# A change to a kernel

A Trainium2 kernel in raw Bass. Each change is traced through the code before it is run; then its result is given, and at the end why.

## The inputs

The reference program's inputs, by name, type and shape:

~~~text
L0_attn_x: float32 [8, 1024, 128]
L0_attn_ln_w: float32 [128]
L0_attn_ln_b: float32 [128]
L0_attn_in_proj_w: float32 [128, 800]
L0_attn_conv_w: float32 [512, 4]
L0_attn_conv_b: float32 [512]
L0_attn_dt_bias: float32 [32]
L0_attn_A_log: float32 [32]
L0_attn_D_skip: float32 [32]
L0_attn_rms_w: float32 [256]
L0_attn_out_proj_w: float32 [256, 128]
L0_attn_mlp_w1: float32 [128, 512]
L0_attn_mlp_b1: float32 [512]
L0_attn_mlp_w2: float32 [512, 128]
L0_attn_mlp_b2: float32 [128]
L0_ffn_Wr: float32 [128, 8]
L0_ffn_br: float32 [8]
L0_ffn_W1: float32 [8, 128, 512]
L0_ffn_b1: float32 [8, 512]
L0_ffn_W2: float32 [8, 512, 128]
L0_ffn_b2: float32 [8, 128]
~~~

## The kernel

This version passes the check below. Parts that the changes do not touch are left out, as marked.

~~~python
from contextlib import ExitStack
import concourse.bass as bass
from concourse import mybir
F32 = mybir.dt.float32
BF16 = mybir.dt.bfloat16
I32 = mybir.dt.int32
U32 = mybir.dt.uint32
ALU = mybir.AluOpType
ACT = mybir.ActivationFunctionType
AX = mybir.AxisListType
P = 128
SEQS, LEN, D = 8, 1024, 128
# ... lines 13 to 15 left out
HEADS, HD, INNER, STATE = 32, 8, 256, 128
TAPS = 4
HALO = TAPS - 1
# ... lines 19 to 35 left out
def need(eng, sem, t, back=0):
    value = t + 1 - back
    if not isinstance(value, int) or value > 0:
        eng.wait_ge(sem, value)
carrier = [None]
def need_apart(eng, sem, t, back=0):
    need(eng, sem, t, back)
    if not isinstance(t, int):
        eng.sem_inc(carrier[0], 1)
def skewed(eng, steps, unroll, head, stages):
    def at(i, which):
        for lag, stage in stages:
            t = i - lag
            if which is None:
                if 0 <= t < steps:
                    stage(t, t % unroll)
            else:
                stage(t, (which - lag) % unroll)
# ... lines 54 to 60 left out
def build(nc, x, ln_w, ln_b, in_proj_w, conv_w, conv_b, dt_bias, A_log, D_skip, rms_w, out_proj_w,
# ... lines 62 to 65 left out
    with ExitStack() as ctx:
        ctx.enter_context(nc.allow_non_contiguous_dma(reason="columns of a few hundred biases, one element a partition"))
# ... lines 68 to 71 left out
        def sem(name):
            s = nc.alloc_semaphore(name=name)
            stage_sems.append(s)
            return s
# ... lines 76 to 95 left out
        tap_w = sb("tap_w", [P, 4, TAPS])
# ... lines 97 to 125 left out
        with ExitStack() as st:
            st.callback(stage_over)
            def sbt(name, shape, dt=F32):
                return st.enter_context(nc.sbuf_tensor(name, shape, dt))
# ... lines 130 to 154 left out
            s_x = [sem(f"n_x{g}") for g in range(STEPS)]
            (loaded, s_first, s_zrow, s_mask, s_ident, s_ones, s_masks, s_eps, s_stat, s_agg, s_root, s_sc, s_sh, s_hna, s_hc, s_hnp,
             s_turn, s_aff, s_halo, s_raw, s_raws, s_back, s_rawr, s_min, s_exp, s_ln, s_a, s_neg, s_dt, s_da, s_pc, s_post, s_pre,
             s_pg, s_gap, s_fin, s_all, s_fold) = (
                 sem("n_" + n) for n in (
# ... lines 160 to 171 left out
            def _(sp):
                for g in range(STEPS):
                    sp.dma_start(xall[:, group(g), :], x_v[g]).then_inc(s_x[g], 16)
                loads = [(wo[:, :, :], out_proj_w.rearrange("(c p) d -> p c d", p=P)),
                         (rmsw[:, :], rms_w.rearrange("(c p) -> p c", p=P)),
                         (w_in[:, :], in_proj_w[:, INNER:INNER + CONV]),
                         (tap_w[:, :, :], conv_w.rearrange("(m p) k -> p m k", p=P)),
# ... lines 179 to 254 left out
            def _(pe):
# ... lines 256 to 272 left out
                def back(q):
                    need(pe, s_raws, q)
                    need(pe, s_rawr, q, 1)
                    by_tile = pX[:, :].rearrange("p (c j h) -> p j c h", c=4, h=HEADS)
                    for j in range(4):
                        i = pe.transpose(by_tile[:, j], raws[:, q % 2, P * j:P * (j + 1)], ident[:, :])
# ... lines 279 to 327 left out
            def _(a):
# ... lines 329 to 338 left out
                def root(g):
                    need(a, s_agg, g)
                    a.activation(sd2[:, group(g)], mv[:, group(g), 1], ACT.Sqrt, bias=eps2[:, 0:1], scale=1.0 + EPS).then_inc(s_root, 1)
                def apply(g):
                    need(a, s_sh, g)
                    need(a, s_turn, g, 2)
                    for b in range(ONACT):
                        t = SEQS * g + b
                        i = a.activation(hn[:, g % 2, b, :], xall[:, t, :], ACT.Identity, bias=shift2[:, t:t + 1], scale=scale2[:, t:t + 1])
                    i.then_inc(s_hna, 1)
                def affine(g):
                    need(a, s_turn, g)
                    for h in range(2):
                        t = SEQS * g + 4 * h
                        i = a.activation(xT[:, t:t + 4, HALO:XBLK], pT[g % 2][:, h, :].rearrange("p (t c) -> p t c", c=P),
                                         ACT.Identity, bias=lnb[:, 0:1], scale=lnw[:, 0:1])
                    i.then_inc(s_aff, 1)
                def kept(q):
                    need(a, s_raw, q)
                    need(a, s_back, q, 2)
                    a.activation(raws[:, q % 2, :], pR[:, :], ACT.Copy).then_inc(s_raws, 1)
# ... lines 360 to 365 left out
                def powers(q):
                    need(a, s_pc, q)
                    a.activation(flat(pre, q), pC[q], ACT.Exp, scale=-1.0).then_inc(s_pre, 1)
# ... lines 369 to 399 left out
            def _(v):
                def statistics(g):
                    v.wait_ge(s_x[g], 16)
                    for b in range(SEQS):
                        i = v.bn_stats(stats[:, SEQS * g + b, :], xall[:, SEQS * g + b, :])
                    i.then_inc(s_stat, 1)
                def moments(g):
                    need(v, s_stat, g)
                    for b in range(SEQS):
                        i = v.bn_aggr(mv[:, SEQS * g + b, :], stats[:, SEQS * g + b, :])
                    i.then_inc(s_agg, 1)
                def invert(g):
                    need(v, s_root, g)
                    v.reciprocal(scale2[:, group(g)], sd2[:, group(g)]).then_inc(s_sc, 1)
                def shift(g):
                    need(v, s_sc, g)
                    need(v, s_agg, g)
                    v.scalar_tensor_tensor(out=shift2[:, group(g)], in0=mv[:, group(g), 0], scalar=-1.0, in1=scale2[:, group(g)],
                                           op0=ALU.mult, op1=ALU.mult).then_inc(s_sh, 1)
                def biased(q):
                    need(v, s_back, q)
                    v.tensor_tensor(dt[:, QT * q:QT * (q + 1), :], pX[:, :].rearrange("p (b h) -> p b h", h=HEADS),
                                    dtb[:, :].unsqueeze(1).broadcast_to([P, QT, HEADS]), ALU.add).then_inc(s_rawr, 1)
                def lesser(q):
                    need(v, s_rawr, q)
                    v.scalar_tensor_tensor(out=flat(work, q), in0=flat(dt, q), scalar=-1.0, in1=flat(dt, q),
                                           op0=ALU.mult, op1=ALU.min).then_inc(s_min, 1)
                def decay(q):
                    need(v, s_ln, q)
                    v.scalar_tensor_tensor(out=flat(dt, q), in0=flat(dt, q), scalar=0.0, in1=flat(work, q),
                                           op0=ALU.max, op1=ALU.add).then_inc(s_dt, 1)
                    need(v, s_dt, q)
                    v.tensor_tensor(da[:, QT * q:QT * (q + 1), :], dt[:, QT * q:QT * (q + 1), :],
                                    aneg[:, :].unsqueeze(1).broadcast_to([P, QT, HEADS]), ALU.mult).then_inc(s_da, 1)
                def weighted(q):
                    need(v, s_pre, q)
                    v.tensor_tensor(flat(pre, q), flat(pre, q), flat(dt, q), ALU.mult).then_inc(s_fin, 1)
                for g in range(STEPS):
                    statistics(g)
                    if g >= 1:
                        invert(g - 1)
                    moments(g)
                    if g >= 1:
                        shift(g - 1)
                    if g == 6:
                        v.wait_ge(s_first, 16 * FIRST)
                        biased(0)
                    if g == 7:
                        lesser(0)
                invert(STEPS - 1)
                shift(STEPS - 1)
                biased(1)
                lesser(1)
                v.tensor_copy(mean[:, :], mv[:, :, 0]).then_inc(s_all, 1)
                need(v, s_root, STEPS)
                v.reciprocal(rstd[:, :], sd1[:, :]).then_inc(s_all, 1)
                v.wait_ge(s_a, 1)
                v.tensor_scalar(aneg[:, :], expa[:, :], -1.0, None, ALU.mult).then_inc(s_neg, 1)
                biased(2)
                lesser(2)
                v.wait_ge(loaded, 16 * LOADS)
                for c in range(2):
                    v.tensor_scalar(w_out[:, c, :], wo[:, c, :], rmsw[:, c:c + 1], None, ALU.mult).then_inc(s_fold, 1)
                v.wait_ge(s_neg, 1)
                biased(3)
                lesser(3)
                for q in range(QUARTERS):
                    decay(q)
                for q in range(QUARTERS):
                    weighted(q)
        with ExitStack() as st:
            st.callback(stage_over)
            G2 = 2
            PAIRS = TILES // G2
            W = G2 * P
            WI = G2 * INNER
            BACK = SEQS // G2
            def sbt(name, shape, dt=F32):
                return st.enter_context(nc.sbuf_tensor(name, shape, dt))
            def pst(name, shape=[P, 512]):
# ... lines 480 to 485 stand in the diff
            xa = sbt("s_xa", [P, 3, WI])
            dx = sbt("s_dx", [P, 4, WI])
            gm = sbt("s_gm", [P, 3, W])
            state = sbt("s_state", [P, SEQS, INNER])
            sa = sbt("s_sa", [P, 3, WI])
            sB = sbt("s_sb", [P, 2, WI])
            y1 = sbt("s_y1", [P, 2, WI])
            y2 = sbt("s_y2", [P, WI])
            zs = sbt("s_zs", [P, 2, WI])
            yg = sbt("s_yg", [P, 2, WI])
            sq = sbt("s_sq", [P, G2, INNER])
            yt = sbt("s_yt", [P, 2, WI])
            extremes = sbt("s_extremes", [P, 8])
            extreme = sbt("s_extreme", [P, 2])
            farther = sbt("s_farther", [P, 1])
            inverse = sbt("s_inverse", [P, 1])
            farthest = sbt("s_farthest", [P, 1])
            pU = [pst("s_pU0"), pst("s_pU1")]
            pS = [pst("s_pSa"), pst("s_pSb")]
            pTr, pG, pY, pO = (pst("s_" + n) for n in ("pTr", "pG", "pY", "pO"))
            (s_z0, s_ptx, s_ptb, s_xt, s_bt, s_bs, s_cs, s_pg, s_gm, s_xa, s_dx, s_ps, s_sa, s_ua, s_sb, s_st, s_py, s_y1,
             s_y2, s_pz, s_zs, s_yg, s_sq, s_pyt, s_yt, s_po, s_o) = (sem("s_" + n) for n in (
                 "zero", "ptx", "ptb", "xt", "bt", "bs", "cs", "pg", "gm", "xa", "dx", "ps", "sa", "ua", "sb", "st", "py", "y1",
# ... lines 509 to 514 stand in the diff
            def staged(stages):
                for i in range(PAIRS + max(lag for lag, _ in stages)):
                    for lag, stage in stages:
                        if 0 <= i - lag < PAIRS:
                            stage(i - lag)
            def heads(ap):
                return ap.rearrange("p (h c) -> p h c", c=HD)
            def spread(f, p):
                return f[:, G2 * p:G2 * (p + 1), :].rearrange("p t h -> p (t h)").unsqueeze(2).broadcast_to([P, G2 * HEADS, HD])
            def columns(m):
                return pU[m % 2][:, 0:G2 * XBLK].rearrange("p (t c) -> p t c", c=XBLK)
            def by_tile(ap):
                return ap.rearrange("p (t c) -> p t c", t=G2)
            def mine(p):
                q = G2 * (p % BACK)
                return state[:, q:q + G2, :].rearrange("p t c -> p (t c)")
            @block.sync
            def _(sp):
                sp.dma_start(x_first[:, :, :], x.rearrange("b (s p) d -> s p b d", p=P)[0]).then_inc(s_xf, 16)
            @block.gpsimd
            def _(g):
                def carry_a(p):
                    need(g, s_py, p, 3)
                    need(g, s_ua, p, 3)
                    need(g, s_st, p, BACK)
                    g.tensor_tensor(heads(sa[:, p % 3, :]), heads(mine(p)), spread(gapA, p), ALU.mult).then_inc(s_sa, 1)
                def scale(p):
                    need(g, s_xt, p)
                    need(g, s_py, p, 3)
                    g.tensor_tensor(heads(xa[:, p % 3, :]), heads(xt[:, p % 2, :]), spread(pre, p), ALU.mult).then_inc(s_xa, 1)
                def skip(p):
                    need(g, s_y2, p, 4)
                    g.tensor_tensor(dx[:, p % 4, :].rearrange("p (t h c) -> p t h c", t=G2, c=HD),
                                    xt[:, p % 2, :].rearrange("p (t h c) -> p t h c", t=G2, c=HD),
                                    dskip[:, :].unsqueeze(1).unsqueeze(3).broadcast_to([P, G2, HEADS, HD]), ALU.mult).then_inc(s_dx, 1)
                def gated(p):
                    need(g, s_y1, p)
                    need(g, s_dx, p)
                    need(g, s_yg, p, 1)
                    g.tensor_tensor(y2[:, :], y1[:, p % 2, :], dx[:, p % 4, :], ALU.add).then_inc(s_y2, 1)
                    need(g, s_y2, p)
                    need(g, s_zs, p)
                    need(g, s_sq, G2 * p + 1, 2 * G2)
                    need(g, s_pyt, p, 2)
                    g.tensor_tensor(yg[:, p % 2, :], y2[:, :], zs[:, p % 2, :], ALU.mult).then_inc(s_yg, 1)
                g.tensor_tensor(mr[:, :], mean[:, :], rstd[:, :], ALU.mult).then_inc(s_mr, 1)
# ... lines 561 to 567 stand in the diff
                    def stage(p):
                        if m < 2:
                            need(pe, s_tap[3][m + 2], p, 1)
                        else:
                            need(pe, s_tap[3][m - 2], p)
                        pe.matmul(pU[m % 2][:, 0:G2 * XBLK], w_in[:, P * m:P * (m + 1)],
                                  xT[:, G2 * p:G2 * (p + 1), :].rearrange("p t c -> p (t c)"), start=True, stop=True).then_inc(s_u[m], 1)
                    return stage
                def turn_x(p):
                    need(pe, s_bt, p, 1)
                    need(pe, s_tap[3][0], p)
                    need(pe, s_tap[3][1], p)
                    for t in range(G2):
                        for m in range(2):
                            i = pe.transpose(pTr[:, INNER * t + P * m:INNER * t + P * (m + 1)], cv[:, p % 2, m, P * t:P * (t + 1)], ident[:, :])
                    i.then_inc(s_ptx, 1)
                def turn_b(p):
                    need(pe, s_xt, p)
                    need(pe, s_tap[3][2], p)
                    for t in range(G2):
                        i = pe.transpose(pTr[:, P * t:P * (t + 1)], cv[:, p % 2, 2, P * t:P * (t + 1)], ident[:, :])
                    i.then_inc(s_ptb, 1)
                def gram(p):
                    need(pe, s_bs, p)
                    need(pe, s_cs, p)
                    need(pe, s_zs, p, 2)
                    for t in range(G2):
                        r = slice(P * t, P * (t + 1))
                        i = pe.matmul(pG[:, r], bs[:, p % 2, r], cs[:, p % 3, r], start=True, stop=True)
                    i.then_inc(s_pg, 1)
                def project_z(p):
                    need(pe, s_gm, p + 1 if p + 1 < PAIRS else p)
                    for t in range(G2):
                        i = pe.matmul(pG[:, INNER * t:INNER * (t + 1)], xT[:, G2 * p + t, HALO:XBLK], w_z[:, :], start=True, stop=True)
                    i.then_inc(s_pz, 1)
                def states(p):
                    need(pe, s_bt, p)
                    need(pe, s_xa, p)
                    need(pe, s_st, p, 1)
                    for t in range(G2):
                        for c in range(2):
                            r = slice(CHUNK * c, CHUNK * (c + 1))
                            i = pe.matmul(pS[c][:, INNER * t:INNER * (t + 1)], bt[r, p % 2, P * t:P * (t + 1)],
                                          xa[r, p % 3, INNER * t:INNER * (t + 1)], start=True, stop=True)
                    i.then_inc(s_ps, 1)
                def outputs(p):
                    need(pe, s_gm, p)
                    need(pe, s_y1, p, 1)
                    for t in range(G2):
                        n = slice(INNER * t, INNER * (t + 1))
                        pe.matmul(pY[:, n], gm[:, p % 3, P * t:P * (t + 1)], xa[:, p % 3, n], start=(t == 0), stop=False,
                                  skip_group_check=True)
                    need(pe, s_sa, p)
                    need(pe, s_sb, p)
                    for t in range(G2):
                        n = slice(INNER * t, INNER * (t + 1))
                        for c, carried in enumerate((sa[:, p % 3, n], sB[:, p % 2, n])):
                            r = slice(CHUNK * c, CHUNK * (c + 1))
                            i = pe.matmul(pY[r, n], cs[:, p % 3, P * t + CHUNK * c:P * t + CHUNK * (c + 1)], carried, start=False, stop=True,
                                          skip_group_check=True)
                    i.then_inc(s_py, 1)
                def turn_out(p):
                    need(pe, s_yg, p)
                    need(pe, s_o, p, 1)
                    for c in range(2 * G2):
                        i = pe.transpose(pO[:, P * c:P * (c + 1)], yg[:, p % 2, P * c:P * (c + 1)], ident[:, :])
                    i.then_inc(s_pyt, 1)
                def out_project(p):
                    need(pe, s_yt, p)
                    for t in range(G2):
                        for c in range(2):
                            r = INNER * t + P * c
                            i = pe.matmul(pO[:, P * t:P * (t + 1)], yt[:, p % 2, r:r + P], w_out[:, c, :], start=(c == 0), stop=(c == 1))
                    i.then_inc(s_po, 1)
                staged([(0, project(0)), (0, project(1)), (3, outputs), (1, gram), (1, turn_x), (0, project(2)), (0, project(3)),
                        (2, states), (1, turn_b), (4, turn_out), (2, project_z), (4, out_project)])
                pe.wait_ge(s_all, 1)
                need(pe, s_bt, PAIRS - 1)
                pe.transpose(pTr[0:1, 0:P], farther[:, :], ident[:, :]).then_inc(s_row, 1)
            @block.scalar
            def _(a):
                def first_tap(m):
                    def stage(p):
                        if m < 2:
                            need(a, s_ptx, p, 2)
                        elif m == 2:
                            need(a, s_ptb, p, 2)
                            need(a, s_bs, p, 2)
                        else:
                            need(a, s_cs, p, 2)
                        need(a, s_u[m], p)
# ... lines 659 to 664 stand in the diff
                    a.activation(bs[:, p % 2, :], cv[:, p % 2, 2, :], ACT.Silu).then_inc(s_bs, 1)
                def silu_c(p):
                    need(a, s_tap[3][3], p)
                    need(a, s_py, p, 3)
                    a.activation(cs[:, p % 3, :], cv[:, p % 2, 3, :], ACT.Silu).then_inc(s_cs, 1)
                def silu_x(p):
                    need(a, s_ptx, p)
                    need(a, s_xa, p, 2)
                    need(a, s_dx, p, 2)
                    a.activation(xt[:, p % 2, :], pTr[:, 0:WI], ACT.Silu).then_inc(s_xt, 1)
                def silu_bt(p):
                    need(a, s_ptb, p)
                    need(a, s_ps, p, 2)
                    a.activation(bt[:, p % 2, :], pTr[:, 0:W], ACT.Silu).then_inc(s_bt, 1)
                def silu_z(p):
                    need(a, s_pz, p)
                    need(a, s_yg, p, 2)
                    a.activation(zs[:, p % 2, :], pG[:, 0:WI], ACT.Silu).then_inc(s_zs, 1)
                def turned(p):
                    need(a, s_pyt, p)
                    need(a, s_po, p, 2)
                    a.activation(yt[:, p % 2, :], pO[:, 0:WI], ACT.Copy).then_inc(s_yt, 1)
                def squares(p):
                    for t in range(G2):
                        need(a, s_sq, G2 * p + t, G2)
                        a.activation(sq[:, t, :], yg[:, p % 2, INNER * t:INNER * (t + 1)], ACT.Square,
                                     accum_out=ssq[:, G2 * p + t:G2 * p + t + 1]).then_inc(s_sq, 1)
                def projected(p):
                    need(a, s_po, p)
                    if p == 0:
                        a.wait_ge(spilled, 32)
                    a.activation(proj[:, G2 * p:G2 * (p + 1), :].rearrange("p t d -> p (t d)"), pO[:, 0:W], ACT.Copy).then_inc(s_o, 1)
                def residual_first(p):
                    q = p - PAIRS + FRONT
                    if q < 0:
                        return
                    if q == 0:
                        a.wait_ge(s_xf, 16)
                        a.wait_ge(s_mm, 1)
                    for i in range(2):
# ... lines 705 to 717 stand in the diff
                                                       op0=ALU.mult, op1=ALU.add).then_inc(s_tap[tap][m], 1)
                    return stage
                def mask(p):
                    need(v, s_pg, p)
                    need(v, s_py, p, 3)
                    v.tensor_tensor(by_tile(gm[:, p % 3, :]), by_tile(pG[:, 0:W]), causal[:, :].unsqueeze(1).broadcast_to([P, G2, P]),
                                    ALU.mult).then_inc(s_gm, 1)
                def add_a(p):
                    need(v, s_ps, p)
                    need(v, s_sa, p)
                    v.tensor_tensor(pS[0][:, 0:WI], sa[:, p % 3, :], pS[0][:, 0:WI], ALU.add).then_inc(s_ua, 1)
                def carry_b(p):
                    need(v, s_ua, p)
                    need(v, s_py, p, 2)
                    v.tensor_tensor(heads(sB[:, p % 2, :]), heads(pS[0][:, 0:WI]), spread(gapB, p), ALU.mult).then_inc(s_sb, 1)
                def add_b(p):
                    need(v, s_sb, p)
                    v.tensor_tensor(mine(p), sB[:, p % 2, :], pS[1][:, 0:WI], ALU.add).then_inc(s_st, 1)
                def scaled(p):
                    need(v, s_py, p)
                    need(v, s_y2, p, 2)
                    v.tensor_tensor(heads(y1[:, p % 2, :]), heads(pY[:, 0:WI]), spread(post, p), ALU.mult).then_inc(s_y1, 1)
                def extremes_of(p):
                    if 4 <= p < 12:
                        k = p - 4
                        part = post[:, TILES // 4 * (k // 2):TILES // 4 * (k // 2 + 1), :].rearrange("p t h -> p (t h)")
                        v.tensor_reduce(extremes[:, 4 * (k % 2) + k // 2:4 * (k % 2) + k // 2 + 1], part, AX.X,
                                        ALU.min if k % 2 else ALU.max).then_inc(s_far, 1)
                    if p == 14:
                        v.wait_ge(s_far, 8)
                        v.tensor_reduce(extreme[:, 0:1], extremes[:, 0:4], AX.X, ALU.max).then_inc(s_ext, 1)
                        v.tensor_reduce(extreme[:, 1:2], extremes[:, 4:8], AX.X, ALU.min).then_inc(s_ext, 1)
                    if p == 15:
                        v.wait_ge(s_ext, 2)
                        v.reciprocal(inverse[:, :], extreme[:, 1:2]).then_inc(s_inv, 1)
                    if p == 16:
                        v.wait_ge(s_inv, 1)
                        v.tensor_tensor(farther[:, :], inverse[:, :], extreme[:, 0:1], ALU.max).then_inc(s_all, 1)
                v.memset(state[:, :, :], 0.0).then_inc(s_z0, 1)
                v.wait_ge(s_z0, 1)
                staged([(0, extremes_of), (0, taps(0)), (1, mask), (3, scaled), (0, taps(2)), (2, add_a), (2, carry_b), (2, add_b)])
                v.wait_ge(s_row, 1)
                v.tensor_reduce(farthest[0:1, :], pTr[0:1, 0:P], AX.X, ALU.max).then_inc(s_all, 1)
                v.wait_ge(s_all, 2)
                v.tensor_scalar(steep[0:1, :], farthest[0:1, :], STEEP, None, ALU.is_gt).then_inc(s_all, 1)
        is_steep = nc.values_load(steep[0:1, 0:1], min_val=0, max_val=1,
                                  skip_runtime_bounds_check_because="a comparison wrote it")
        with nc.If(is_steep > 0):
            with ExitStack() as st:
                st.callback(stage_over)
                def sbt(name, shape, dt=F32):
                    return st.enter_context(nc.sbuf_tensor(name, shape, dt))
                def pst(name, shape=[P, 512]):
                    return st.enter_context(nc.psum_tensor(name, shape, F32))
                dts, das = pre, post
                upto = sbt("g_upto", [P, P])
                after = sbt("g_after", [P, P])
                cv = sbt("g_cv", [P, 4, P])
                xs, bs, cs, bt, ud, ed, wt = (sbt("g_" + n, [P, P]) for n in ("xs", "bs", "cs", "bt", "ud", "ed", "wt"))
                gram_ = sbt("g_gram", [P, P])
                xt, zs, xd, xr, dx, y0, y1, y2, yg, sq, yt = (sbt("g_" + n, [P, INNER]) for n in (
                    "xt", "zs", "xd", "xr", "dx", "y0", "y1", "y2", "yg", "sq", "yt"))
                da_t, e_upto, e_after, e_all = (sbt("g_" + n, [P, HEADS]) for n in ("da", "eupto", "eafter", "eall"))
                state = sbt("g_state", [P, SEQS, INNER])
                decayed = sbt("g_decayed", [P, INNER])
                pU = [pst("g_pU0"), pst("g_pU1")]
                pTr, pG, pD, pY, pS, pO = (pst("g_" + n) for n in ("pTr", "pG", "pD", "pY", "pS", "pO"))
                (s_masks, s_const, s_done, s_u, s_tap, s_xs, s_b, s_c, s_z, s_pz, s_ptr, s_xt, s_bt, s_da, s_sums, s_exp, s_pg,
                 s_g, s_xd, s_xr, s_dx, s_ud, s_pd, s_ed, s_w, s_py, s_pi, s_ps, s_dec, s_ya, s_yb, s_yc, s_yg, s_pyt, s_yt,
                 s_po) = (sem("g_" + n) for n in (
                     "masks", "const", "done", "u", "tap", "xs", "b", "c", "z", "pz", "ptr", "xt", "bt", "da", "sums", "exp", "pg",
                     "g", "xd", "xr", "dx", "ud", "pd", "ed", "w", "py", "pi", "ps", "dec", "ya", "yb", "yc", "yg", "pyt", "yt",
                     "po"))
                s_dts = sem("g_dts")
                block = st.enter_context(nc.Block())
                def flat1(ap):
                    return ap.rearrange("p a c -> p (a c)")
                def heads(ap):
                    return ap.rearrange("p (h c) -> p h c", c=HD)
                def over_channels(f):
# ... lines 798 to 815 left out
                def _(pe):
                    pe.wait_ge(s_masks, 4)
                    with pe.Fori(0, TILES) as t:
# ... lines 819 to 823 left out
                        i.then_inc(s_u, 1)
                        need(pe, s_xs, t)
                        pe.matmul(pG[:, P:P + INNER], xs[:, :], w_z[:, :], start=True, stop=True).then_inc(s_pz, 1)
                        pe.wait_ge(s_tap, 4 * t + 4)
                        for m in range(3):
                            i = pe.transpose(pTr[:, P * m:P * (m + 1)], cv[:, m, :], ident[:, :])
# ... lines 830 to 861 left out
                def _(a):
                    with a.Fori(0, TILES) as t:
                        need(a, s_u, t)
                        for m in range(4):
                            i = a.activation(cv[:, m, :], pU[m // 2][:, XBLK * (m % 2):XBLK * (m % 2) + P], ACT.Identity,
                                             bias=tap_b[:, m:m + 1], scale=tap_w[:, m, 0:1])
                        i.then_inc(s_tap, 1)
# ... lines 869 to 873 left out
                        a.activation(bs[:, :], cv[:, 2, :], ACT.Silu).then_inc(s_b, 1)
                        a.activation(cs[:, :], cv[:, 3, :], ACT.Silu).then_inc(s_c, 1)
# ... lines 876 to 884 left out
                        a.activation(yt[:, :], pO[:, 0:2 * P], ACT.Copy).then_inc(s_yt, 1)
                        a.activation(sq[:, :], yg[:, :], ACT.Square, accum_out=ssq[:, bass.ds(t, 1)]).then_inc(s_done, 1)
                        need(a, s_po, t)
                        a.activation(at_tile(proj, t), pO[:, 2 * P:3 * P], ACT.Copy).then_inc(s_done, 1)
                @block.vector
                def _(v):
# ... lines 891 to 895 left out
                    with v.Fori(0, TILES) as t:
                        need(v, s_u, t)
                        v.tensor_copy(xs[:, :], xT[:, bass.ds(t, 1), HALO:XBLK].rearrange("p a c -> p (a c)")).then_inc(s_xs, 1)
                        v.tensor_copy(da_t[:, :], at_tile(das, t)).then_inc(s_da, 1)
                        for tap in range(1, TAPS):
                            v.wait_ge(s_tap, 4 * t + tap)
                            for m in range(4):
                                c0 = XBLK * (m % 2) + tap
                                i = v.scalar_tensor_tensor(out=cv[:, m, :], in0=pU[m // 2][:, c0:c0 + P], scalar=tap_w[:, m, tap:tap + 1],
                                                           in1=cv[:, m, :], op0=ALU.mult, op1=ALU.add)
                            i.then_inc(s_tap, 1)
# ... lines 907 to 933 left out
        with ExitStack() as st:
# ... lines 935 to 937 left out
            def sbt(name, shape, dt=F32):
                return st.enter_context(nc.sbuf_tensor(name, shape, dt))
# ... lines 940 to 958 left out
            s_x = [sem(f"m_x{k}") for k in range(2)]
            (s_r, s_res, s_h0, s_h0b, s_pT, s_hT, s_ph, s_h1a, s_h1b, s_pm, s_at, s_un, s_x1, s_xl, s_keep, s_px, s_xlT, s_pl,
             s_lg, s_hn) = (sem("m_" + n) for n in (
                 "r", "res", "h0", "h0b", "pT", "hT", "ph", "h1a", "h1b", "pm", "at", "un", "xone", "xl", "keep", "px",
                 "xlT", "pl", "lg", "hn"))
            s_ph2 = sem("m_ph2")
            s_extra2 = sem("m_extra2")
            s_st = [sem(f"m_st{i}") for i in range(3)]
            s_var = [sem(f"m_var{i}") for i in range(3)]
            s_sd = [sem(f"m_sd{i}") for i in range(3)]
            s_rs = [sem(f"m_rs{i}") for i in range(3)]
# ... lines 970 to 998 left out
            def _(a):
                def root(n):
                    def stage(g, m):
                        k = m % NB
                        need(a, s_var[n], g)
                        need(a, s_rs[n], g, NB)
                        a.activation(sd[:, n, k], mv[:, n, k, :, 1], ACT.Sqrt, bias=eps[:, 0:1]).then_inc(s_sd[n], 1)
                    return stage
                def centre_x(g, m):
# ... lines 1008 to 1011 left out
                    for i in range(G):
                        t = bass.ds(G * g + i, 1)
                        ins = a.activation(res[:, m % NB, i, :], rows[:, t, 0:D].rearrange("p a d -> p (a d)"), ACT.Identity, bias=minus_m[:, t], scale=rstd[:, t])
                    ins.then_inc(s_res, 1)
                def turned(g, m):
                    need(a, s_pT, g)
                    need(a, s_ph, g, NB)
                    a.activation(hT[:, m % NB, :], pT[:, 0:N], ACT.Identity, bias=lnb[:, 0:1], scale=lnw[:, 0:1]).then_inc(s_hT, 1)
# ... lines 1020 to 1027 left out
                def turned_xl(g, m):
                    need(a, s_px, g)
                    need(a, s_pl, g, NB)
                    a.activation(xlT[:, m % NB, :], pX[:, 0:N], ACT.Copy).then_inc(s_xlT, 1)
                a.activation(sd_y[:, :], ssq[:, :], ACT.Sqrt, bias=eps[:, 0:1], scale=1.0 / INNER).then_inc(s_extra2, 1)
                skewed8(a, [(0, centre_x), (1, root(0)), (7, root(1)), (10, root(2)), (3, turned), (12, turned_xl), (4, relus)])
            @block.vector
            def _(v):
                def x1_of(g):
                    return lambda i: x1[:, bass.ds(G * g + i, 1), :].rearrange("p a d -> p (a d)")
                def statistics(n, of):
                    def stage(g, m):
                        need(v, s_rs[n], g, NB)
                        need(v, (s_h0, s_at, s_x1)[n], g)
                        for i in range(G):
                            ins = v.bn_stats(stats[:, n, m % NB, i, :], of(g, m % NB)(i))
                        ins.then_inc(s_st[n], 1)
                    return stage
                def moments(n):
                    def stage(g, m):
                        need_apart(v, s_st[n], g)
                        for i in range(G):
                            ins = v.bn_aggr(mv[:, n, m % NB, i, :], stats[:, n, m % NB, i, :])
                        ins.then_inc(s_var[n], 1)
                    return stage
# ... lines 1053 to 1095 left out
                def invert(n):
                    def stage(g, m):
                        need(v, s_sd[n], g)
                        v.reciprocal(rs[:, n, m % NB], sd[:, n, m % NB]).then_inc(s_rs[n], 1)
                    return stage
# ... lines 1101 to 1146 left out
        with ExitStack() as st:
            st.callback(stage_over)
            def sbt(name, shape, dt=F32):
                return st.enter_context(nc.sbuf_tensor(name, shape, dt))
# ... lines 1151 to 1161 left out
            SET = 4
            SETS = 2 * TILES // SET
# ... lines 1164 to 1168 left out
            s_hot, s_mm, s_rows = sem("r_hot"), sem("r_mm"), sem("r_rows")
            s_here, s_high, s_low, s_bits = (sem("r_" + n) for n in ("here", "high", "low", "bits"))
# ... lines 1171 to 1185 left out
            s_c, s_v, s_ex, s_exp, s_q, s_pg, s_tot, s_end, s_off, s_pos, s_pi, s_go = (
                sem("r_" + n) for n in ("c", "v", "ex", "exp", "q", "pg", "tot", "end", "off", "pos", "pi", "go"))
            s_digit, s_cand, s_later, s_found, s_cnt_v, s_cnt_a, s_hi, s_low_i, s_lo, s_fine = (
                sem("r_" + n) for n in ("digit", "cand", "later", "found", "cnt_v", "cnt_a", "hi", "low_i", "lo", "fine"))
# ... lines 1190 to 1198 left out
            def sets(eng, stage):
                for k in range(4):
                    stage(0, k)
                with eng.Fori(1, SETS // 4 - 1) as j:
                    for k in range(4):
                        stage(j, k)
                for k in range(4):
                    stage(SETS // 4 - 1, k)
# ... lines 1207 to 1258 left out
            def _(a):
# ... lines 1260 to 1262 left out
                a.activation(lo[:, :], lo_i[:, :], ACT.Copy, scale=2.0 ** -LOW).then_inc(s_lo, 1)
# ... lines 1264 to 1272 left out
                def low_digit(j, k):
# ... lines 1274 to 1276 left out
                    a.activation(digits[:, k, :, 1, :], here[:, k], ACT.Identity, scale=own[:, 0:1]).then_inc(s_low, 1)
                sets(a, low_digit)
            @block.tensor
            def _(pe):
# ... lines 1281 to 1295 left out
                def place(j, k):
# ... lines 1297 to 1300 left out
                    for u in range(SET):
                        first, last = (isinstance(i, int) and (i, u) == x for x in ((0, 0), (SETS - 1, SET - 1)))
                        ins = pe.matmul(pL[:, 0:2 * COLS], hot[:, k, u, :], digits[:, k, u].rearrange("p d c -> p (d c)"),
                                        start=first, stop=last)
# ... lines 1305 to 1307 left out
            def _(v):
# ... lines 1309 to 1370 left out
                for first, last in ((0, COARSE - 1), (COARSE, ROUNDS - 1)):
                    for i in range(first, last + 1):
                        counts(i)
                        if i > first:
                            proceed(i - 1)
                            if i < last:
# ... lines 1377 to 1380 left out
                        if i < last:
                            next_cand(i)
                    proceed(last)
                    need(v, s_found, last + (2 if last >= COARSE else 1))
                    if last < ROUNDS - 1:
# ... lines 1386 to 1451 left out
        with ExitStack() as st:
# ... lines 1453 to 1464 left out
            def sbt(name, shape, dt=F32):
                return st.enter_context(nc.sbuf_tensor(name, shape, dt))
# ... lines 1467 to 1491 left out
            s_in = [sem(f"c_in{g}") for g in range(GROUPS)]
            (s_ys2, s_st, s_var, s_nm, s_sd, s_rs, s_sh, s_yna, s_ot, s_out) = (
                sem("c_" + n) for n in ("ys", "st", "var", "minus", "sd", "rs", "shift", "yna", "ot", "out"))
# ... lines 1495 to 1502 left out
            def in_turn(steps, stages):
                for i in range(steps + max(lag for lag, _ in stages)):
                    for lag, stage in stages:
                        if 0 <= i - lag < steps:
                            stage(i - lag)
# ... lines 1508 to 1510 left out
            s_we = [sem("e_we0"), sem("e_we1")]
            s_xg = [sem(f"e_xg{k}") for k in range(RING)]
            s_scat = [sem(f"e_scat{k}") for k in range(RING)]
            (s_rows, s_turned, s_bias, s_g1, s_g2, s_gate, s_pt, s_xgT, s_ph, s_h, s_po, s_o, s_pb, s_yo) = (
                sem("e_" + n) for n in ("rows", "turned", "bias", "g1", "g2", "gate", "pt", "xgT", "ph", "h", "po", "o", "pb", "yo"))
            block = st.enter_context(nc.Block())
            def staged(stages):
                in_turn(TOTAL, stages)
            def expert(n):
                return n // STEP
            def columns(n):
                return slice(starts[n], starts[n + 1])
# ... lines 1523 to 1548 left out
            def _(g):
# ... lines 1550 to 1566 left out
                staged([(0, fetch), (LAG, leave)])
# ... lines 1568 to 1579 left out
            def _(pe):
# ... lines 1581 to 1611 left out
                staged([(2, up), (3, down), (4, back), (0, turn)])
            @block.scalar
            def _(a):
# ... lines 1615 to 1628 left out
                a.activation(bcols[:, :], pB[:, 0:NR], ACT.Copy).then_inc(s_bias, 1)
                a.wait_ge(s_bias, 1)
                staged([(2, silus), (3, outs)])
# ... lines 1632 to 1635 left out
                def normal(g):
                    need(a, s_sh, g)
                    for i in range(widths[g]):
                        t = first_tile[g] + i
                        ins = a.activation(ys[:, t, :], ys[:, t, :], ACT.Identity, bias=c_sh[:, g, i:i + 1], scale=c_rs[:, g, i:i + 1])
# ... lines 1641 to 1643 left out
            def _(v):
                def gates_of(n):
# ... lines 1646 to 1648 left out
                    v.tensor_tensor(g1[:, k, 0:w], xg[:, k, 0:w, D], is_first[:, columns(n)], ALU.mult).then_inc(s_g1, 1)
                    v.tensor_tensor(g2[:, k, 0:w], xg[:, k, 0:w, D + 1], is_other[:, columns(n)], ALU.mult).then_inc(s_g2, 1)
# ... lines 1651 to 1665 left out
                staged([(4, results), (0, fetched), (0, gates_of)])
# ... lines 1667 to 1703 left out
~~~

## The check

Each version is built for the chip and then run in the instruction-level simulator with its race detector on. The run must end, and the outputs must be finite and agree with the reference within bounds. A version can fail by a data race, a semaphore race, a deadlock, NaN or inf, wrong values, a read of memory that it has not written, or a refusal by the build. The simulator fills memory that was never written with NaN and refuses most reads of bytes that still belong to an earlier tile.

## Change 1, to the kernel above

~~~diff
--- before.py
+++ after.py
@@ -480,6 +480,7 @@
                 return st.enter_context(nc.psum_tensor(name, shape, F32))
             cv = sbt("s_cv", [P, 2, 4, W])
             bs = sbt("s_bs", [P, 2, W])
+            last = sbt("s_last", [P, 2, 2, W])
             cs = sbt("s_cs", [P, 3, W])
             xt = sbt("s_xt", [P, 2, WI])
             bt = sbt("s_bt", [P, 2, W])
@@ -509,6 +510,7 @@
                  "y2", "pz", "zs", "yg", "sq", "pyt", "yt", "po", "o"))
             s_u, s_tap0, s_tap1, s_tap2, s_tap3 = ([sem(f"s_{n}{m}") for m in range(4)] for n in ("u", "ta", "tb", "tc", "td"))
             s_tap = [s_tap0, s_tap1, s_tap2, s_tap3]
+            s_last = [sem("s_last2"), sem("s_last3")]
             s_far, s_ext, s_inv, s_all, s_row = (sem("s_" + n) for n in ("far", "ext", "inv", "all", "row"))
             s_xf, s_mr, s_mm = (sem("s_" + n) for n in ("xfirst", "mr", "mm"))
             block = st.enter_context(nc.Block())
@@ -561,7 +563,13 @@
                 g.wait_ge(s_mr, 1)
                 g.tensor_scalar(minus_m[:, :], mr[:, :], -1.0, None, ALU.mult).then_inc(s_mm, 1)
                 g.wait_ge(s_z0, 1)
-                staged([(1, carry_a), (1, scale), (3, gated), (1, skip)])
+                def add_last(m):
+                    def stage(p):
+                        need(g, s_tap[2][m], p)
+                        need(g, s_last[m - 2], p)
+                        g.tensor_tensor(cv[:, p % 2, m, :], cv[:, p % 2, m, :], last[:, p % 2, m - 2, :], ALU.add).then_inc(s_tap[3][m], 1)
+                    return stage
+                staged([(1, carry_a), (1, scale), (3, gated), (1, skip), (0, add_last(2)), (0, add_last(3))])
             @block.tensor
             def _(pe):
                 def project(m):
@@ -659,6 +667,13 @@
                         a.activation(by_tile(cv[:, p % 2, m, :]), columns(m)[:, :, 0:P], ACT.Identity,
                                      bias=tap_b[:, m:m + 1], scale=tap_w[:, m, 0:1]).then_inc(s_tap[0][m], 1)
                     return stage
+                def last_tap(m):
+                    def stage(p):
+                        need(a, s_tap[3][m], p, 2)
+                        need(a, s_u[m], p)
+                        a.activation(by_tile(last[:, p % 2, m - 2, :]), columns(m)[:, :, TAPS - 1:TAPS - 1 + P], ACT.Copy,
+                                     scale=tap_w[:, m, TAPS - 1:TAPS]).then_inc(s_last[m - 2], 1)
+                    return stage
                 def silu_b(p):
                     need(a, s_tap[3][2], p)
                     need(a, s_pg, p, 2)
@@ -705,13 +720,15 @@
                         t = 2 * q + i
                         a.activation(res[:, q, i, :], x_first[:, t, :], ACT.Identity, bias=minus_m[:, t:t + 1], scale=rstd[:, t:t + 1])
                 staged([(0, first_tap(0)), (0, first_tap(1)), (1, silu_b), (1, silu_c), (5, projected), (1, silu_x), (0, first_tap(2)),
-                        (0, first_tap(3)), (1, silu_bt), (4, turned), (4, squares), (2, silu_z), (2, residual_first)])
+                        (0, last_tap(2)), (0, first_tap(3)), (0, last_tap(3)), (1, silu_bt), (4, turned), (4, squares), (2, silu_z), (2, residual_first)])
             @block.vector
             def _(v):
                 def taps(m0):
                     def stage(p):
-                        for tap in range(1, TAPS):
+                        for tap in range(1, TAPS if m0 == 0 else TAPS - 1):
                             for m in (m0, m0 + 1):
+                                if m0 and tap == 1:
+                                    need(v, s_last[m - 2], p)
                                 need(v, s_tap[tap - 1][m], p)
                                 v.scalar_tensor_tensor(out=by_tile(cv[:, p % 2, m, :]), in0=columns(m)[:, :, tap:tap + P],
                                                        scalar=tap_w[:, m, tap:tap + 1], in1=by_tile(cv[:, p % 2, m, :]),
~~~

### Trace

1. Hunks in order.
- Buffers: `last`, [P, 2, 2, W] fp32 in SBUF, with W = 256, so 4096 bytes a partition.
- Semaphores: `s_last[0]` and `s_last[1]`.
- Pool: `add_last(2)` and `add_last(3)` at lag 0, at the end of each trip. They read `cv` and `last`, write `cv[:, p % 2, m, :]` and increment `s_tap[3][m]`.
- ACT: `last_tap(m)` reads `columns(m)` in bank `pU[m % 2]`, writes `last` and increments `s_last[m - 2]`.
- ACT schedule: each `last_tap` follows its `first_tap`.
- DVE: `taps(2)` stops at tap 2 and waits on `s_last[m - 2]` before tap 1. `taps(0)` keeps its range.

2. Shapes. `columns(m)` is [P, 2, XBLK] over 2·XBLK columns. With XBLK = 128 + HALO = 131 that is 262 fp32, inside a 512-element bank. The slice `TAPS - 1:TAPS - 1 + P` is 3:131, the last legal window. `by_tile(last[...])` is [P, 2, 128], which matches. Pool adds [P, 256] to [P, 256].

3. Legality. Are the Pool operands allowed? Both are SBUF fp32; the Trainium skill's GPSIMD page bars PSUM only, and `pU` is read by ACT and DVE alone. The ACTIVATE takes a per-partition scale pointer, `tap_w[:, m, 3:4]`, [P, 1] fp32. The page on activation tables allows scale as an immediate or a pointer and gives Copy special operand handling without saying how it treats a pointer scale. The printed code uses Copy only with a plain scale, so a small doubt about the build stays.

4. Arithmetic. Before, m = 2, 3 received bias + w0·u0, then w1, w2, w3 on DVE. Now tap 0 is on ACT, taps 1 and 2 on DVE, and w3·u3 is made by ACT and added on Pool. Each tap is counted once, and Copy adds no bias. The order in which the taps are added does not change. `range(1, TAPS if m0 == 0 else TAPS - 1)` gives 1, 2, 3 for m0 = 0 and 1, 2 for m0 = 2, so `s_tap[3][0..1]` still come from DVE and `s_tap[3][2..3]` only from Pool.

5. Does bank `pU[0]` see ACT and DVE at once? For m = 2, ACT runs `first_tap(2)`, then `last_tap(2)`. DVE at tap 1 waits `need(v, s_last[m - 2], p)`, value p + 1, and `need(v, s_tap[0][2], p)`. Both ACT reads have completed by then. For m = 3, `s_last[1]` does the same in `pU[1]`. While DVE reads `pU[0]` for m = 2, ACT reads `pU[1]`, another bank. The m = 0, 1 reads ended before `project(2)` and `project(3)`, which wait on `s_tap[3][m - 2]`.

6. Is `pU[0]` overwritten by PE too early? `project(0)(p + 1)` waits `need(pe, s_tap[3][m + 2], p, 1)`, value p + 1 of Pool's increment. Pool incremented only after `s_tap[2][2]` ≥ p + 1 (DVE's last read done) and `s_last[0]` ≥ p + 1 (ACT's read done). The chain is transitive and covers both readers.

7. Reuse of `last[:, p % 2]`. At p = 2 ACT writes slot 0, which Pool read at p = 0. `need(a, s_tap[3][m], p, 2)` asks value 1, Pool's completion of p = 0. At p = 0 and 1 the value is ≤ 0, so nothing is waited for. Pool reads slot p only after `s_last` ≥ p + 1, so no unwritten byte is read.

8. Reuse of `cv[:, p % 2, 2]`. Readers after Pool are `silu_b` and `turn_b`, both waiting on `s_tap[3][2]` ≥ p + 1. `first_tap(2)(p + 2)` waits for `s_ptb` and `s_bs` of p. For m = 3 the reader is `silu_c`, and `first_tap(3)` waits on `s_cs`. Pool's in-place write follows DVE's tap 2 through `need(g, s_tap[2][m], p)`. DVE's next write to the slot needs `s_tap[0][m]` ≥ p + 3, which follows those ACT waits.

9. Semaphore races. Each of `s_last[0]`, `s_last[1]`, `s_tap[2][m]` and `s_tap[3][m]` has one incrementing engine, once a trip. Every wait names the exact count reached by that engine's in-order increments. Their names go through `sem`, so they join `stage_sems`; the body of `stage_over` is left out.

10. Can the new Pool dependency close a cycle? Take middle trip i = 10. Pool runs carry_a(9), scale(9), gated(7), skip(9), add_last(10).
- scale(9) needs `s_xt` of 9: ACT trip 10 `silu_x(9)`, placed before `last_tap(2)`. It needs `s_ptx` of 9 from PE trip 10 `turn_x`, before `project(2)`. `turn_x(9)` needs `s_bt` of 8, from ACT trip 9.
- `silu_x(9)` also needs `s_xa` and `s_dx` of 7, from Pool trip 8.
- gated(7) needs `s_y1` of 7: DVE trip 10 `scaled(7)`, placed before `taps(2)`. It needs `s_py` of 7, PE trip 10 `outputs(7)`, which needs `s_sa` of 7 (Pool trip 8) and `s_sb` of 7 (DVE trip 9). `s_zs` of 7 is ACT trip 9.
- DVE `mask(9)` precedes `scaled(7)`. It needs gram(9), which needs silu_b(9) and silu_c(9), hence Pool's add_last(9) from trip 9.
- add_last(10) needs DVE trip 10 `taps(2)`, which needs ACT `last_tap(10)`, which needs PE `project(2)` and `project(3)` of 10, which need only `taps(0)(10)`.

No link points to a later Pool item.

11. The other direction: PE trip 11 begins with `project(0)(11)` waiting for Pool's add_last(2)(10). Does Pool trip 10 need anything of PE trip 11? Its needs stop at `turn_x(9)`, `outputs(7)` and `project(3)(10)`, all trip 10, besides `s_pyt` of 5 from trip 9. PE trip 10 items after `project(3)`: states(8) needs `s_xa` of 8, Pool trip 9; turn_b(9) needs `s_tap[3][2]` of 9, Pool trip 9; turn_out(6) needs `s_yg` of 6, Pool trip 9 gated(6). All earlier.

12. Ends. Trip 0: Pool has only add_last(0), fed by `s_z0`, ACT and DVE trip 0. DVE signals `s_z0` before `staged`. Last: add_last(PAIRS − 1) runs at i = PAIRS − 1, and trip PAIRS serves `silu_b`, `silu_c` and `turn_b`, then the lagged stages. All p are covered.

13. Space. The growth is 4 KiB. Printed stage buffers come to roughly 76 KiB before it, but the persistent ones (`xT`, `proj`, the decay tables, `res`) are declared in omitted lines, so the total cannot be formed. The name `last` is reused later only as a local loop variable.

14. Weighing. No race, cycle or unwritten read appears. What remains is a build refusal over space or the Copy pointer scale, neither shown by a printed line. The riskiest new access is ACT's second read of `pU[m % 2]` beside DVE's taps, closed by `need(v, s_last[m - 2], p)`. The version is expected to pass.

Verdict before the run: it passes the check (chance of passing: 86 in 100).

### Result

The version passed the check. It also gave the right result on a Trainium2 chip.

## Why change 1 passed

A near version failed with a data race:

~~~text
PsumBankConflict: PSUM bank conflict (core 0): Activation READ(s_pU0) and the earlier DVE READ(s_pU0) both use PSUM bank 0, partitions 0-31, and nothing orders them: the earlier instruction is DVE instruction #177 and engine Activation is only synchronized with DVE instructions through #176.
[cut]
~~~

From that version to this one:

~~~diff
--- before.py
+++ after.py
@@ -721,5 +721,5 @@
                         a.activation(res[:, q, i, :], x_first[:, t, :], ACT.Identity, bias=minus_m[:, t:t + 1], scale=rstd[:, t:t + 1])
                 staged([(0, first_tap(0)), (0, first_tap(1)), (1, silu_b), (1, silu_c), (5, projected), (1, silu_x), (0, first_tap(2)),
-                        (0, first_tap(3)), (0, last_tap(2)), (0, last_tap(3)), (1, silu_bt), (4, turned), (4, squares), (2, silu_z), (2, residual_first)])
+                        (0, last_tap(2)), (0, first_tap(3)), (0, last_tap(3)), (1, silu_bt), (4, turned), (4, squares), (2, silu_z), (2, residual_first)])
             @block.vector
             def _(v):
@@ -728,4 +728,6 @@
                         for tap in range(1, TAPS if m0 == 0 else TAPS - 1):
                             for m in (m0, m0 + 1):
+                                if m0 and tap == 1:
+                                    need(v, s_last[m - 2], p)
                                 need(v, s_tap[tap - 1][m], p)
                                 v.scalar_tensor_tensor(out=by_tile(cv[:, p % 2, m, :]), in0=columns(m)[:, :, tap:tap + P],
~~~

The easiest place to break is bank `pU[0]`, read for m = 2 by two engines: ACT in `first_tap(2)` and `last_tap(2)`, DVE in `taps(2)`. The DVE wait `need(v, s_tap[tap - 1][m], p)` at tap 1 covers only `first_tap`. What keeps ACT's second read apart is `need(v, s_last[m - 2], p)`, value p + 1, passed only when `last_tap` has completed.

The near version lacks that line, and its ACT list puts `first_tap(3)` ahead of `last_tap(2)`. The message reports an Activation read and a DVE read of `s_pU0` that nothing orders. It names no source line. The ACT read is likely `last_tap(2)`, and DVE #177 likely tap 1 of m = 2. ACT's knowledge through #176 fits the wait on `s_u[3]`, behind `need(pe, s_tap[3][m - 2], p)`.

Moving `last_tap(2)` forward would not order the pair by itself (not run): DVE is released by `first_tap(2)` alone. The wait does.

That two reads conflict is in both the message and the Trainium skill's PSUM page, which measures ScalarE read with VectorE read as an error with mostly wrong data.

Overwriting is closed too: `project(0)` waits for Pool's `s_tap[3][2]`, which follows both readers.

The trace in hindsight. Step 5 decided it, and the near version's message confirms the pair it guards; step 6 closed the overwrite.

Step 13 is false twice. "roughly 76 KiB": the printed stage buffers before `last` add up to 75,776 bytes, 74 KiB, plus 52 bytes of small tiles. "reused later only as a local loop variable": `place` also assigns it in `first, last = (isinstance(i, int)`.

Step 2 used XBLK = 131, whose definition is left out; the printed `HALO:XBLK` slice in `affine`, matched with `pT` rearranged with `c=P`, gives the same value. Steps 9 and 13 also touched left-out lines (`stage_over`, persistent buffers) and said so.

The result settles both open doubts: the build accepts `ACT.Copy` with a pointer scale, and the space suffices. The chip's right result was reported separately from the simulator pass.

To carry over. When a second engine's read of a PSUM bank is added beside another engine's reads in the same quadrant, check that something, such as a wait, orders that new read too against them, not only the first read, since two engines' reads of one bank and quadrant also collide when nothing orders them.
